# Software-pipeline rebalancing in a fused attention and adapter kernel: token transposes one stage earlier, per-side query/key hand-over, constant mixing moved forward

A Trainium2 kernel in raw Bass, reviewed for correctness before it was run.

## The reference

~~~python
import numpy as np
import jax
import jax.numpy as jnp
def _softmax(x, axis=-1):
    return jax.nn.softmax(x, axis=axis)
def _gelu(x):
    return jax.nn.gelu(x, approximate=True)
def _silu(x):
    return jax.nn.silu(x)
def _sigmoid(x):
    return jax.nn.sigmoid(x)
def _layernorm(x, axis=-1, eps=1e-05):
    m = jnp.mean(x, axis=axis, keepdims=True)
    v = jnp.var(x, axis=axis, keepdims=True)
    return (x - m) / jnp.sqrt(v + eps)
def _scatter_add(tgt, idx, src, axis=0):
    return tgt.at[idx].add(src)
def _segment_sum(src, seg, n):
    return jax.ops.segment_sum(src, seg, n)
kernel_name = 'mk_prb_d1_jaxref_r8_3bb996'
def setup_inputs(seed: int=0):
    np.random.seed(seed)
    _w = jnp.asarray
    def _L0_attn_setup():
        import jax, jax.numpy as jnp
        import numpy as np
        H = 8
        LN_EPS = 1e-05
        key = jax.random.key(seed)
        ks = jax.random.split(key, 4)
        B, S, D = (4, 256, 128)
        x = jax.random.normal(ks[0], (B, S, D), dtype=jnp.float32)
        sc = 1.0 / np.sqrt(D)
        Wq = jax.random.normal(ks[1], (D, D), dtype=jnp.float32) * sc
        Wk = jax.random.normal(ks[2], (D, D), dtype=jnp.float32) * sc
        Wv = jax.random.normal(ks[3], (D, D * H), dtype=jnp.float32) * sc
        return {'x': x, 'Wq': Wq, 'bq': jnp.zeros((D,), jnp.float32), 'Wk': Wk, 'bk': jnp.zeros((D,), jnp.float32), 'Wv': Wv, 'bv': jnp.zeros((D * H,), jnp.float32), 'gamma': jnp.ones((D,), jnp.float32), 'beta': jnp.zeros((D,), jnp.float32)}
    _L0_attn_in = _L0_attn_setup()
    def _L0_ffn_setup():
        import jax, jax.numpy as jnp
        import numpy as np
        key = jax.random.key(seed)
        k_x, k_W, k_b, k_ids, k_w = jax.random.split(key, 5)
        N_ADAPTERS, D_OUT, D_IN = (32, 128, 128)
        B, S = (2, 256)
        K = 8
        x = jax.random.normal(k_x, (B, S, D_IN), dtype=jnp.float32)
        W = jax.random.normal(k_W, (N_ADAPTERS, D_OUT, D_IN), dtype=jnp.float32)
        b = jax.random.normal(k_b, (N_ADAPTERS, D_OUT), dtype=jnp.float32)
        ids = jax.random.randint(k_ids, (K,), 0, N_ADAPTERS, dtype=jnp.int64)
        weights = jax.random.uniform(k_w, (K,), dtype=jnp.float32)
        return {'x': x, 'W': W, 'b': b, 'ids': ids, 'weights': weights}
    _L0_ffn_in = _L0_ffn_setup()
    _d = {'L0_attn_x': _L0_attn_in['x'], 'L0_attn_Wq': _L0_attn_in['Wq'], 'L0_attn_bq': _L0_attn_in['bq'], 'L0_attn_Wk': _L0_attn_in['Wk'], 'L0_attn_bk': _L0_attn_in['bk'], 'L0_attn_Wv': _L0_attn_in['Wv'], 'L0_attn_bv': _L0_attn_in['bv'], 'L0_attn_gamma': _L0_attn_in['gamma'], 'L0_attn_beta': _L0_attn_in['beta'], 'L0_ffn_W': _L0_ffn_in['W'], 'L0_ffn_b': _L0_ffn_in['b'], 'L0_ffn_ids': _L0_ffn_in['ids'], 'L0_ffn_weights': _L0_ffn_in['weights']}
    _x0 = _d['L0_attn_x']
    _d['L0_attn_x'] = jax.random.normal(jax.random.fold_in(jax.random.key(seed), 1), (16, 256, 128), dtype=_x0.dtype)
    del _x0
    return _d
def reference(L0_attn_x, L0_attn_Wq, L0_attn_bq, L0_attn_Wk, L0_attn_bk, L0_attn_Wv, L0_attn_bv, L0_attn_gamma, L0_attn_beta, L0_ffn_W, L0_ffn_b, L0_ffn_ids, L0_ffn_weights):
    def _L0_attn_ref(x, Wq, bq, Wk, bk, Wv, bv, gamma, beta):
        import jax, jax.numpy as jnp
        import numpy as np
        H = 8
        LN_EPS = 1e-05
        B, S, D = x.shape
        dk = D // H
        mu = jnp.mean(x, axis=-1, keepdims=True)
        var = jnp.mean(jnp.square(x - mu), axis=-1, keepdims=True)
        xn = (x - mu) * jax.lax.rsqrt(var + LN_EPS) * gamma + beta
        q = (xn @ Wq + bq).reshape(B, S, H, dk).transpose(0, 2, 1, 3)
        k = (xn @ Wk + bk).reshape(B, S, H, dk).transpose(0, 2, 1, 3)
        v = (xn @ Wv + bv).reshape(B, S, H, D).transpose(0, 2, 1, 3)
        scores = jnp.einsum('bhsd,bhtd->bhst', q, k) / jnp.sqrt(jnp.asarray(dk, x.dtype))
        p = jax.nn.softmax(scores, axis=-1)
        att = jnp.einsum('bhst,bhtd->bhsd', p, v)
        out = att.reshape(S, B, D, H).sum(axis=-1).reshape(B, S, D)
        return out
    def _L0_ffn_ref(x, W, b, ids, weights):
        import jax, jax.numpy as jnp
        import numpy as np
        Wsel = W[ids]
        bsel = b[ids]
        out = jnp.einsum('k,kod,bsd->bso', weights, Wsel, x)
        out = out + jnp.einsum('k,ko->o', weights, bsel)
        return out
    x = L0_attn_x
    xn = _layernorm(x, axis=-1)
    x = x + _L0_attn_ref(xn, L0_attn_Wq, L0_attn_bq, L0_attn_Wk, L0_attn_bk, L0_attn_Wv, L0_attn_bv, L0_attn_gamma, L0_attn_beta) + _L0_ffn_ref(xn, L0_ffn_W, L0_ffn_b, L0_ffn_ids, L0_ffn_weights)
    return x
_drawn_inputs = setup_inputs
def setup_inputs(seed=0):
    import zlib
    import numpy as np
    out = dict(_drawn_inputs(seed))
    spreads = {'L0_attn_bq': (0.0, 0.8),
     'L0_attn_bk': (0.0, 0.8),
     'L0_attn_bv': (0.0, 0.493),
     'L0_attn_gamma': (1.0, 0.6),
     'L0_attn_beta': (0.0, 0.546)}
    factors = {}
    for name, (base, spread) in spreads.items():
        noise = np.random.default_rng([zlib.crc32(name.encode()), seed]).standard_normal(out[name].shape)
        drawn = base * np.exp(spread * noise) if base else spread * noise
        out[name] = jnp.asarray(drawn.astype(out[name].dtype))
    for name, factor in factors.items():
        out[name] = (out[name] * factor).astype(out[name].dtype)
    return out
~~~

## The kernel before

This version passed the check below.

~~~python
from contextlib import ExitStack
import concourse.bass as bass
from concourse import mybir
F32 = mybir.dt.float32
BF16 = mybir.dt.bfloat16
I32 = mybir.dt.int32
ALU = mybir.AluOpType
ACT = mybir.ActivationFunctionType
AX = mybir.AxisListType
P = 128
EPS = 1e-5
RING = 4
LEAD_Z, LEAD_PROJ, LEAD_STACK, LEAD_MAX, LEAD_ROWS, LAG_OUT = 5, 4, 3, 2, 1, -1
def build(nc, x, Wq, bq, Wk, bk, Wv, bv, gamma, beta, W, b, ids, weights, out):
    B, S, D = x.shape
    HG = Wv.shape[1]
    H = HG // D
    DK = D // H
    G = D // H
    K = ids.shape[0]
    N_AD = W.shape[0]
    TT = S // P
    NT = B * TT
    C = D // G
    A = S // C
    STACK = 6 * DK
    ROWS = STACK + 2
    HALF = H // 2
    SCALE = float(DK) ** -0.5
    assert D == P and A == 32 and G * C == D and HALF * A == P and B % RING == 0
    scratch = nc.dram_tensor("parts_dram", (RING, 6, P * S), BF16, kind="Internal").ap()
    x_tiles = x.rearrange("b (t p) d -> p (b t) d", p=P)
    out_tiles = out.rearrange("b (t p) d -> p (b t) d", p=P)
    with ExitStack() as ctx:
        def sb(name, shape, dt=F32):
            return ctx.enter_context(nc.sbuf_tensor(name, shape, dt))
        def ps(name, shape, dt=F32):
            return ctx.enter_context(nc.psum_tensor(name, shape, dt))
        def sem(name):
            return ctx.enter_context(nc.semaphore(name))
        x_flat = sb("x_flat", [P, NT * D])
        x_sb = x_flat[:, :].rearrange("p (n d) -> p n d", d=D)
        wq_sb, wk_sb = sb("wq_sb", [P, D]), sb("wk_sb", [P, D])
        wq_ord, wk_ord = sb("wq_ord", [P, D]), sb("wk_ord", [P, D])
        wqg, wkg = sb("wqg", [P, D]), sb("wkg", [P, D])
        wv_sb = sb("wv_sb", [P, HG])
        bv_sb = sb("bv_sb", [1, HG])
        wsel = sb("wsel", [P, K, D])
        bsel = sb("bsel", [K, D])
        ids_sb, ids_col = sb("ids_sb", [1, K], I32), sb("ids_col", [K, 1], I32)
        mix_all = sb("mix_all", [P, K])
        mix_col = sb("mix_col", [K, 1])
        mix_rows = sb("mix_rows", [K, P])
        gamma_col, beta_col = sb("gamma_col", [P, 1]), sb("beta_col", [P, 1])
        bq_col, bk_col = sb("bq_col", [P, 1]), sb("bk_col", [P, 1])
        bias_qk = sb("bias_qk", [P, 2])
        ones = sb("ones", [P, P])
        warm = sb("warm", [P, 1])
        zeros = sb("zeros", [P, 2 * S])
        ident = sb("ident", [P, P])
        ident_bf = sb("ident_bf", [P, P], BF16)
        mix_ident = sb("mix_ident", [P, K, P])
        beta_bc = sb("beta_bc", [P, P])
        wv_sum = sb("wv_sum", [P, H * G])
        bv_sum = sb("bv_sum", [1, H * G])
        w_vy = sb("w_vy", [P, 2 * D])
        adapter_bias = sb("adapter_bias", [P, D])
        out_bias = sb("out_bias", [P, TT, D])
        bn = sb("bn", [P, NT, 6])
        mean_var = sb("mean_var", [P, NT * 2])
        var_in, std0, rstd0 = sb("var_in", [P, 2, NT]), sb("std0", [P, 2, NT]), sb("rstd0", [P, 2, NT])
        std, rstd = sb("std", [P, 2, NT]), sb("rstd", [P, 2, NT])
        rstd_flat = rstd[:, :, :].rearrange("p a n -> p (a n)")
        ratio = sb("ratio", [P, NT])
        z = sb("z", [P, RING, TT, D])
        zt_sb = sb("zt_sb", [P, RING, S])
        qk32 = sb("qk32", [P, 2, 2, S])
        rest = sb("rest", [P, 2, S])
        parts = sb("parts", [P, 2, 6, S], BF16)
        stack = sb("stack", [ROWS, RING, 2, H, S], BF16)
        nmax = sb("nmax", [P, 2, H * TT])
        nmax_parts = sb("nmax_parts", [P, 2, 2 * H * TT], BF16)
        nmax_rows = sb("nmax_rows", [2 * H * TT, 2, P], BF16)
        probs = sb("probs", [P, H, TT, S])
        values = sb("values", [P, RING, TT, H, 2 * G])
        adapters = sb("adapters", [P, RING, TT, D])
        att = sb("att", [P, 2, TT, C, 2 * G])
        rden = sb("rden", [P, 2, TT, C])
        normed = sb("normed", [P, 2, TT, D])
        summed = sb("summed", [P, 2, TT, D])
        result = sb("result", [P, 2, TT, D])
        max_ps = [ps(f"max_ps{i}", [P, TT, S]) for i in range(2)]
        exp_ps = [ps(f"exp_ps{i}", [P, TT, S]) for i in range(2)]
        out_ps = ps("out_ps", [P, 2 * S])
        zt_ps = ps("zt_ps", [P, 2 * S])
        qk_ps = ps("qk_ps", [P, 2, S])
        vy_ps = ps("vy_ps", [P, TT, 2 * D])
        nmax_ps = zt_ps[:, S:2 * S].bitcast(BF16)
        bias_ps = exp_ps[0][:, 0, 0:2]
        vbias_ps = exp_ps[0][:, 0, P:2 * P]
        abias_ps = exp_ps[0][:, 1, 0:P]
        adapt_ps = exp_ps[1][:, 0, 0:P]
        x_first, x_second, x_third = sem("x_first"), sem("x_second"), sem("x_third")
        ids_loaded, qk_loaded, v_loaded = sem("ids_loaded"), sem("qk_loaded"), sem("v_loaded")
        bias_loaded = sem("bias_loaded")
        mix_loaded, adapters_loaded, abias_loaded = sem("mix_loaded"), sem("adapters_loaded"), sem("abias_loaded")
        ones_ready, ident_ready, pool_setup, dve_setup = sem("ones_ready"), sem("ident_ready"), sem("pool_setup"), sem("dve_setup")
        var_ready, std_ready, wqk_ready, bias_ready = sem("var_ready"), sem("std_ready"), sem("wqk_ready"), sem("bias_ready")
        bias_in_psum, vbias_ready, mix_ready = sem("bias_in_psum"), sem("vbias_ready"), sem("mix_ready")
        mixed_in_psum, consts_ready = sem("mixed_in_psum"), sem("consts_ready")
        z_ready, zt_in_psum, zt_in_sbuf = sem("z_ready"), sem("zt_in_psum"), sem("zt_in_sbuf")
        qk_in_psum, qk_in_sbuf = sem("qk_in_psum"), sem("qk_in_sbuf")
        split_steps, parts_stored = sem("split_steps"), sem("parts_stored")
        stack_loaded = [sem(f"stack_loaded{i}") for i in range(RING)]
        rows_loaded = [sem(f"rows_loaded{i}") for i in range(RING)]
        max_scores, max_done, nmax_split = sem("max_scores"), sem("max_done"), sem("nmax_split")
        nmax_in_psum, nmax_in_sbuf = sem("nmax_in_psum"), sem("nmax_in_sbuf")
        exp_scores, exp_done, out_in_psum = sem("exp_scores"), sem("exp_done"), sem("out_in_psum")
        vy_in_psum, values_ready, adapters_ready = sem("vy_in_psum"), sem("values_ready"), sem("adapters_ready")
        att_ready, rden_ready, normed_ready = sem("att_ready"), sem("rden_ready"), sem("normed_ready")
        final_steps = sem("final_steps")
        stored = [sem(f"stored{i}") for i in range(2)]
        def steps(engine, step, before=()):
            def one(t, base):
                step(lambda lead: base + (t + lead), lambda lead: (t + lead) % RING,
                     lambda lead: not isinstance(base, int) or 0 <= t + lead < B)
            first = -LAG_OUT
            turns = (B - LEAD_Z - first) // RING
            for t in range(-LEAD_Z, first):
                for work in [w for at, w in before if at == t]:
                    work()
                one(t, 0)
            with engine.Fori(0, turns) as i:
                for t in range(first, first + RING):
                    one(t, i * RING)
            for t in range(first + turns * RING, B - LAG_OUT):
                one(t, 0)
        START = 16
        started = [out_in_psum, final_steps, exp_scores, exp_done, att_ready, *stack_loaded, *rows_loaded, *stored]
        def release(engine, semaphore, value, start=0):
            if not isinstance(value, int) or value > 0:
                engine.wait_ge(semaphore, value + start)
        STATS = [(0, TT), (TT, 4 * TT), (4 * TT, NT)]
        LOADS = 3
        def stack_count(n, s, more):
            return (n - s) * (LOADS * 16 // RING) + more * 16
        block = ctx.enter_context(nc.Block())
        @block.sync
        def _(sp):
            sp.dma_start(x_sb[:, 0:TT, :], x_tiles[:, 0:TT, :]).then_inc(x_first, 16)
            sp.dma_start(x_sb[:, TT:4 * TT, :], x_tiles[:, TT:4 * TT, :]).then_inc(x_second, 16)
            sp.dma_start(beta_col[:, :], beta.rearrange("(p a) -> p a", a=1)).then_inc(bias_loaded, 16)
            with nc.allow_non_contiguous_dma(reason="two vectors of 128 numbers, reordered"):
                for bias, col in ((bq, bq_col), (bk, bk_col)):
                    sp.dma_start(col[:, :], bias.rearrange("(h k a) -> k h a", k=DK, a=1)).then_inc(bias_loaded, 16)
            sp.dma_start(ids_sb[:, :], ids.rearrange("(a k) -> a k", a=1)).then_inc(ids_loaded, 16)
            sp.dma_start(ids_col[:, :], ids.rearrange("(k a) -> k a", a=1)).then_inc(ids_loaded, 16)
            sp.dma_start(wv_sb[:, :], Wv).then_inc(v_loaded, 16)
            sp.dma_start(bv_sb[:, :], bv.rearrange("(a n) -> a n", a=1)).then_inc(v_loaded, 16)
            sp.dma_start(x_sb[:, 4 * TT:NT, :], x_tiles[:, 4 * TT:NT, :]).then_inc(x_third, 16)
            sp.dma_start(mix_col[:, :], weights.rearrange("(k a) -> k a", a=1)).then_inc(mix_loaded, 16)
            sp.dma_start(mix_all[:, :], weights.rearrange("(a k) -> a k", a=1).to_broadcast([P, K]))\
              .then_inc(mix_loaded, 16)
            sp.wait_ge(ids_loaded, 32)
            for k in range(K):
                which = sp.value_load(ids_sb[0:1, k:k + 1], min_val=0, max_val=N_AD - 1)
                sp.dma_start(wsel[:, k, :], W[bass.ds(which, 1)].rearrange("n o i -> o (n i)"))\
                  .then_inc(adapters_loaded, 16)
            def step(batch, slot, runs):
                if runs(LEAD_STACK):
                    n, s = batch(LEAD_STACK), slot(LEAD_STACK)
                    release(sp, exp_scores, (n - RING + 1) * H, START)
                    sp.wait_ge(parts_stored, n * 16 + 16)
                    row = 0
                    for count in (3, 2, 1):
                        sp.dma_start(
                            stack[row:row + count * DK, s, :, :, :].rearrange("r a h s -> r a (h s)"),
                            scratch[s, 3 - count:3 + count, :].rearrange("(a r) (k n) -> (r k) a n", a=2, k=DK))\
                          .then_inc(stack_loaded[s], 16)
                        row += count * DK
                if runs(LEAD_ROWS):
                    n, s = batch(LEAD_ROWS), slot(LEAD_ROWS)
                    sp.wait_ge(nmax_in_sbuf, n + 1)
                    sp.dma_start(stack[STACK:ROWS, s, 0, :, :].rearrange("r h s -> r (h s)"),
                                 nmax_rows[:, s % 2, :]).then_inc(rows_loaded[s], 16)
                if runs(LEAD_PROJ):
                    n, s = batch(LEAD_PROJ), slot(LEAD_PROJ)
                    release(sp, stack_loaded[s], stack_count(n, s, 0), START)
                    sp.wait_ge(split_steps, n * 3 + 3)
                    sp.dma_start(scratch[s].rearrange("r (p s) -> p r s", p=P), parts[:, s % 2, :, :])\
                      .then_inc(parts_stored, 16)
                if runs(LAG_OUT):
                    n, s = batch(LAG_OUT), slot(LAG_OUT)
                    sp.wait_ge(final_steps, n * 2 + 2 + START)
                    sp.dma_start(out_tiles[:, bass.ds(n * TT, TT), :], result[:, s % 2, :, :])\
                      .then_inc(stored[s % 2], 16)
            steps(sp, step)
            for q in stored:
                sp.wait_ge(q, 16 * B // 2 + START)
        @block.gpsimd
        def _(pool):
            pool.memset(ident[:, :], 0.0).then_inc(pool_setup, 1)
            pool.memset(zeros[:, :], 0.0).then_inc(pool_setup, 1)
            pool.wait_ge(pool_setup, 2)
            pool.affine_select(out=ident[:, :], in_=ident[:, :], compare_op=ALU.not_equal, fill=1.0, base=0,
                               pattern=[[-1, P]], channel_multiplier=1).then_inc(ident_ready, 1)
            pool.wait_ge(ident_ready, 1)
            pool.tensor_tensor(ident_bf[:, :], ident[:, :], zeros[:, 0:P], ALU.add).then_inc(ident_ready, 1)
            pool.wait_ge(ident_ready, 2)
            pool.memset(stack[STACK:ROWS, 0, 1, :, :], 1.0).then_inc(pool_setup, 1)
            pool.wait_ge(pool_setup, 3)
            pool.wait_ge(ids_loaded, 32)
            pool.indirect_dma_start(bsel[:, :], None, b, bass.IndirectOffsetOnAxis(ap=ids_col[:, 0:1], axis=0))\
                .then_inc(abias_loaded, 16)
            def constants():
                pool.memset(values[:, :, :, :, G:2 * G], 1.0).then_inc(pool_setup, 1)
                for s in range(1, RING):
                    pool.wait_ge(pool_setup, 3 + s)
                    pool.memset(stack[STACK:ROWS, s, 1, :, :], 1.0).then_inc(pool_setup, 1)
                pool.wait_ge(pool_setup, 3 + RING)
            def step(batch, slot, runs):
                if runs(LEAD_ROWS):
                    n, s = batch(LEAD_ROWS), slot(LEAD_ROWS)
                    nmax_n = nmax[:, s % 2, :]
                    high, low = nmax_parts[:, s % 2, 0:H * TT], nmax_parts[:, s % 2, H * TT:2 * H * TT]
                    pool.wait_ge(max_done, n * H + H)
                    release(pool, nmax_in_psum, n - 1)
                    pool.tensor_tensor(high, nmax_n, zeros[:, 0:H * TT], ALU.add).then_inc(nmax_split, 1)
                    pool.wait_ge(nmax_split, n * 2 + 1)
                    pool.tensor_tensor(low, nmax_n, high, ALU.subtract).then_inc(nmax_split, 1)
                if runs(LEAD_PROJ):
                    n, s = batch(LEAD_PROJ), slot(LEAD_PROJ)
                    qk_n, none = qk32[:, s % 2, :, :], zeros[:, :].rearrange("p (a s) -> p a s", a=2)
                    low, middle, high = parts[:, s % 2, 0:6:5, :], parts[:, s % 2, 1:5:3, :], parts[:, s % 2, 2:4, :]
                    pool.wait_ge(qk_in_sbuf, n * 2 + 2)
                    release(pool, split_steps, n * 3)
                    pool.tensor_tensor(rest[:, :, :], qk_n, high, ALU.subtract).then_inc(split_steps, 1)
                    pool.wait_ge(split_steps, n * 3 + 1)
                    pool.tensor_tensor(middle, rest[:, :, :], none, ALU.add).then_inc(split_steps, 1)
                    pool.wait_ge(split_steps, n * 3 + 2)
                    pool.tensor_tensor(low, rest[:, :, :], middle, ALU.subtract).then_inc(split_steps, 1)
                if runs(LAG_OUT):
                    n, s = batch(LAG_OUT), slot(LAG_OUT)
                    summed_n = summed[:, s % 2, :, :].rearrange("p t d -> p (t d)")
                    pool.wait_ge(adapters_ready, n * TT + TT)
                    pool.wait_ge(normed_ready, n + 1)
                    pool.tensor_tensor(summed_n, normed[:, s % 2, :, :].rearrange("p t d -> p (t d)"),
                                       adapters[:, s, :, :].rearrange("p t d -> p (t d)"), ALU.add)\
                        .then_inc(final_steps, 1)
                    pool.wait_ge(final_steps, n * 2 + 1 + START)
                    release(pool, stored[s % 2], (n - s % 2) * 8, START)
                    pool.tensor_tensor(result[:, s % 2, :, :].rearrange("p t d -> p (t d)"), summed_n,
                                       x_flat[:, bass.ds(n * TT * D, TT * D)], ALU.add).then_inc(final_steps, 1)
            steps(pool, step, before=[(-LEAD_PROJ + 2, constants)])
        @block.scalar
        def _(act):
            act.dma_start(wq_sb[:, :], Wq).then_inc(qk_loaded, 16)
            act.dma_start(gamma_col[:, :], gamma.rearrange("(p a) -> p a", a=1)).then_inc(qk_loaded, 16)
            act.dma_start(wk_sb[:, :], Wk).then_inc(qk_loaded, 16)
            act.wait_ge(ones_ready, 1)
            nc.scalar.activation(warm[:, :], ones[:, 0:1], ACT.Sqrt)
            def roots(group):
                def work():
                    lo, hi = STATS[group]
                    act.wait_ge(var_ready, 2 * group + 2)
                    nc.scalar.activation(std0[:, :, lo:hi], var_in[:, :, lo:hi], ACT.Sqrt).then_inc(std_ready, 1)
                return work
            def step(batch, slot, runs):
                def exponentials(*heads):
                    for u in heads if runs(0) else ():
                        n = batch(0)
                        act.wait_ge(exp_scores, n * H + u + 1 + START)
                        if u % HALF == 0:
                            release(act, out_in_psum, n * 2 + (u // HALF - 1), START)
                        nc.scalar.activation(probs[:, u, :, :], exp_ps[u % 2][:, :, :], ACT.Exp, scale=SCALE)\
                          .then_inc(exp_done, 1)
                def tokens():
                    if runs(LEAD_PROJ):
                        n, s = batch(LEAD_PROJ), slot(LEAD_PROJ)
                        act.wait_ge(zt_in_psum, n + 1)
                        release(act, vy_in_psum, n - RING + 1)
                        nc.scalar.activation(zt_sb[:, s, :], zt_ps[:, 0:S], ACT.Copy).then_inc(zt_in_sbuf, 1)
                def queries_keys():
                    if runs(LEAD_PROJ):
                        n, s = batch(LEAD_PROJ), slot(LEAD_PROJ)
                        act.wait_ge(qk_in_psum, n + 1)
                        release(act, split_steps, (n - 2) * 3 + 1)
                        release(act, parts_stored, (n - 1) * 16)
                        if isinstance(n, int) and n == 0:
                            act.wait_ge(bias_ready, 1)
                        for side in range(2):
                            bias = bias_qk[:, side:side + 1]
                            nc.scalar.activation(qk32[:, s % 2, side, :], qk_ps[:, side, :], ACT.Identity, bias=bias)
                            nc.scalar.activation(parts[:, s % 2, 2 + side, :], qk_ps[:, side, :], ACT.Identity,
                                                 bias=bias).then_inc(qk_in_sbuf, 1)
                def maxima():
                    if runs(LEAD_ROWS):
                        n, s = batch(LEAD_ROWS), slot(LEAD_ROWS)
                        act.wait_ge(nmax_in_psum, n + 1)
                        if not isinstance(n, int) or n >= 2:
                            before = (s - 2) % RING
                            act.wait_ge(rows_loaded[before],
                                        n * (16 // RING) + (16 - (2 + before) * (16 // RING) + START))
                        nc.scalar.activation(nmax_rows[:, s % 2, :], nmax_ps[0:2 * H * TT, 0:P], ACT.Copy)\
                          .then_inc(nmax_in_sbuf, 1)
                def value_columns():
                    if runs(LEAD_ROWS):
                        n, s = batch(LEAD_ROWS), slot(LEAD_ROWS)
                        act.wait_ge(vy_in_psum, n + 1)
                        release(act, out_in_psum, n * 2 - 2 * (RING - 1), START)
                        for t in range(TT):
                            last = nc.scalar.activation(values[:, s, t, :, 0:G],
                                                        vy_ps[:, t, 0:D].rearrange("p (h g) -> p h g", g=G), ACT.Copy)
                        last.then_inc(values_ready, 1)
                tokens()
                exponentials(0)
                queries_keys()
                exponentials(1, 2)
                maxima()
                exponentials(3, 4)
                value_columns()
                exponentials(5, 6, 7)
            steps(act, step, before=[(-LEAD_Z, roots(0)), (-LEAD_Z + 1, roots(1)), (-LEAD_ROWS, roots(2))])
        @block.vector
        def _(dve):
            done = [0]
            def link(ins):
                done[0] += 1
                ins.then_inc(dve_setup, 1)
                dve.wait_ge(dve_setup, done[0])
            mv = mean_var[:, :].rearrange("p (n a) -> p n a", a=2)
            def statistics(group):
                lo, hi = STATS[group]
                dve.wait_ge((x_first, x_second, x_third)[group], 16)
                for n in range(lo, hi):
                    last = nc.vector.bn_stats(bn[:, n, :], x_sb[:, n, :])
                link(last)
                for n in range(lo, hi):
                    last = nc.vector.bn_aggr(mv[:, n, :], bn[:, n, :])
                link(last)
                nc.vector.tensor_scalar(var_in[:, 0, lo:hi], mv[:, lo:hi, 1], EPS, None, ALU.add).then_inc(var_ready, 1)
                nc.vector.tensor_scalar(var_in[:, 1, lo:hi], mv[:, lo:hi, 1], 1.0 + EPS, EPS * EPS,
                                        ALU.mult, ALU.add).then_inc(var_ready, 1)
            def deviations(group):
                lo, hi = STATS[group]
                v, s0, r0 = var_in[:, :, lo:hi], std0[:, :, lo:hi], rstd0[:, :, lo:hi]
                s1, r1 = std[:, :, lo:hi], rstd[:, :, lo:hi]
                dve.wait_ge(std_ready, group + 1)
                link(nc.vector.reciprocal(r0, s0))
                link(nc.vector.tensor_tensor(s1, v, r0, ALU.mult))
                link(nc.vector.tensor_tensor(s1, s1, s0, ALU.add))
                link(nc.vector.tensor_scalar(s1, s1, 0.5, None, ALU.mult))
                link(nc.vector.reciprocal(r1, s1))
                link(nc.vector.tensor_tensor(ratio[:, lo:hi], std[:, 1, lo:hi], rstd[:, 0, lo:hi], ALU.mult))
            def first():
                nc.vector.memset(ones[:, :], 1.0).then_inc(ones_ready, 1)
                statistics(0)
                dve.wait_ge(qk_loaded, 48)
                for w, ordered, scaled in ((wq_sb, wq_ord, wqg), (wk_sb, wk_ord, wkg)):
                    by_column = w[:, :].rearrange("p (h k) -> p k h", k=DK)
                    nc.vector.tensor_copy(ordered[:, :].rearrange("p (k h) -> p k h", k=DK), by_column)
                    nc.vector.tensor_scalar(scaled[:, :].rearrange("p (k h) -> p k h", k=DK), by_column,
                                            gamma_col[:, :], None, ALU.mult).then_inc(wqk_ready, 1)
                deviations(0)
            def second():
                dve.wait_ge(bias_in_psum, 1)
                dve.wait_ge(bias_loaded, 48)
                nc.vector.tensor_tensor(bias_qk[:, 0:1], bias_ps[:, 0:1], bq_col[:, :], ALU.add)
                nc.vector.tensor_tensor(bias_qk[:, 1:2], bias_ps[:, 1:2], bk_col[:, :], ALU.add).then_inc(bias_ready, 1)
                statistics(1)
                deviations(1)
            def third():
                dve.wait_ge(v_loaded, 32)
                link(nc.vector.tensor_reduce(wv_sum[:, :], wv_sb[:, :].rearrange("p (n j) -> p n j", j=H), AX.X, ALU.add))
                nc.vector.tensor_reduce(bv_sum[:, :], bv_sb[:, :].rearrange("p (n j) -> p n j", j=H), AX.X, ALU.add)
                nc.vector.tensor_scalar(w_vy[:, 0:D], wv_sum[:, :], gamma_col[:, :], None, ALU.mult)
                nc.vector.tensor_scalar(beta_bc[:, :], ones[:, :], beta_col[:, :], None, ALU.mult)
                dve.wait_ge(mix_loaded, 32)
                dve.wait_ge(ident_ready, 1)
                nc.vector.tensor_scalar(mix_rows[:, :], ones[0:K, :], mix_col[:, :], None, ALU.mult).then_inc(vbias_ready, 1)
                for k in range(K):
                    last = nc.vector.tensor_scalar(mix_ident[:, k, :], ident[:, :], mix_all[:, k:k + 1], None, ALU.mult)
                last.then_inc(mix_ready, 1)
                statistics(2)
            def fourth():
                deviations(2)
                dve.wait_ge(mixed_in_psum, 1)
                nc.vector.tensor_copy(w_vy[:, D:2 * D], adapt_ps)
                link(nc.vector.tensor_copy(adapter_bias[:, :], abias_ps))
                for t in range(TT):
                    for j in range(HALF):
                        q = slice(A * j, A * j + A)
                        head = (t * HALF + j) * G
                        last = nc.vector.tensor_tensor(
                            out_bias[q, t, :].rearrange("p (c g) -> p c g", g=G),
                            vbias_ps[q, head:head + G].rearrange("p (a g) -> p a g", a=1).to_broadcast([A, C, G]),
                            adapter_bias[q, :].rearrange("p (c g) -> p c g", g=G), ALU.add)
                last.then_inc(consts_ready, 1)
            def step(batch, slot, runs):
                def maxima(*heads):
                    n, s = batch(LEAD_MAX), slot(LEAD_MAX)
                    for u in heads if runs(LEAD_MAX) else ():
                        if u == 0:
                            release(dve, nmax_split, (n - 1) * 2)
                        dve.wait_ge(max_scores, n * H + u + 1)
                        nc.vector.tensor_reduce(nmax[:, s % 2, u * TT:(u + 1) * TT], max_ps[u % 2][:, :, :], AX.X,
                                                ALU.max, negate=True).then_inc(max_done, 1)
                def mixture(t):
                    n, s = batch(LEAD_ROWS), slot(LEAD_ROWS)
                    if runs(LEAD_ROWS):
                        if t == 0:
                            dve.wait_ge(values_ready, n + 1)
                            release(dve, final_steps, n * 2 - 2 * (RING - 1), START)
                        nc.vector.scalar_tensor_tensor(adapters[:, s, t, :], vy_ps[:, t, D:2 * D],
                                                       ratio[:, bass.ds(n * TT + t, 1)], out_bias[:, t, :],
                                                       ALU.mult, ALU.add).then_inc(adapters_ready, 1)
                def normalized():
                    n, s = batch(LEAD_Z), slot(LEAD_Z)
                    if runs(LEAD_Z):
                        release(dve, zt_in_psum, n - RING + 1)
                    for t in range(TT) if runs(LEAD_Z) else ():
                        tile = n * TT + t
                        nc.vector.tensor_scalar(z[:, s, t, :], x_flat[:, bass.ds(tile * D, D)],
                                                mean_var[:, bass.ds(tile * 2, 1)], rstd_flat[:, bass.ds(tile + NT, 1)],
                                                ALU.subtract, ALU.mult).then_inc(z_ready, 1)
                o, s = batch(LAG_OUT), slot(LAG_OUT)
                att_o, rden_o = att[:, s % 2, :, :, :], rden[:, s % 2, :, :]
                maxima(0, 1, 2)
                if runs(LAG_OUT):
                    dve.wait_ge(out_in_psum, o * 2 + 2 + START)
                    nc.vector.transpose(att_o.rearrange("p t c g -> p (t c) g"),
                                        out_ps[:, :].rearrange("p (t a c) -> p t c a", t=TT, c=C)).then_inc(att_ready, 1)
                maxima(3)
                if runs(LAG_OUT):
                    dve.wait_ge(att_ready, o + 1 + START)
                    nc.vector.reciprocal(rden_o, att_o[:, :, :, G]).then_inc(rden_ready, 1)
                maxima(4)
                if runs(LAG_OUT):
                    dve.wait_ge(rden_ready, o + 1)
                    release(dve, final_steps, o * 2 - 3, START)
                    nc.vector.tensor_tensor(
                        normed[:, s % 2, :, :].rearrange("p t (c g) -> p (t c) g", g=G),
                        att_o.rearrange("p t c g -> p (t c) g")[:, :, 0:G],
                        rden_o.rearrange("p t (c a) -> p (t c) a", a=1).to_broadcast([P, TT * C, G]),
                        ALU.mult).then_inc(normed_ready, 1)
                maxima(5)
                mixture(0)
                mixture(1)
                maxima(6)
                normalized()
                maxima(7)
            steps(dve, step, before=[(-LEAD_Z, first), (-LEAD_Z + 1, second), (-LEAD_MAX, third), (-LEAD_ROWS, fourth)])
        @block.tensor
        def _(pe):
            for q in started:
                pe.sem_inc(q, START)
            def biases():
                pe.wait_ge(wqk_ready, 2)
                pe.wait_ge(bias_loaded, 48)
                nc.tensor.matmul(bias_ps[:, 0:1], wq_ord[:, :], beta_col[:, :], start=True, stop=True)
                nc.tensor.matmul(bias_ps[:, 1:2], wk_ord[:, :], beta_col[:, :], start=True, stop=True)\
                  .then_inc(bias_in_psum, 1)
                pe.wait_ge(ident_ready, 2)
            def mixing():
                pe.wait_ge(bias_ready, 1)
                pe.wait_ge(vbias_ready, 1)
                nc.tensor.matmul(vbias_ps, beta_bc[:, :], wv_sum[:, :], start=True, stop=False)
                nc.tensor.matmul(vbias_ps, ones[0:1, :], bv_sum[:, :], start=False, stop=True)
                pe.wait_ge(abias_loaded, 16)
                nc.tensor.matmul(abias_ps, mix_rows[:, :], bsel[:, :], start=True, stop=True)
                pe.wait_ge(mix_ready, 1)
                pe.wait_ge(adapters_loaded, 16 * K)
                for k in range(K):
                    last = nc.tensor.matmul(adapt_ps, wsel[:, k, :], mix_ident[:, k, :], start=(k == 0), stop=(k == K - 1))
                last.then_inc(mixed_in_psum, 1)
            def step(batch, slot, runs):
                def pass1(u):
                    if runs(LEAD_MAX):
                        n, s = batch(LEAD_MAX), slot(LEAD_MAX)
                        if u == 0:
                            pe.wait_ge(stack_loaded[s], stack_count(n, s, LOADS) + START)
                        release(pe, max_done, n * H + u - 1)
                        for t in range(TT):
                            last = nc.tensor.matmul(max_ps[u % 2][:, t, :], stack[0:STACK, s, 0, u, t * P:(t + 1) * P],
                                                    stack[0:STACK, s, 1, u, :], start=True, stop=True)
                        last.then_inc(max_scores, 1)
                def pass2(u):
                    if runs(0):
                        n, s = batch(0), slot(0)
                        if u == 0:
                            pe.wait_ge(rows_loaded[s], (n - s) * (16 // RING) + 16 + START)
                        release(pe, exp_done, n * H + u - 1, START)
                        for t in range(TT):
                            last = nc.tensor.matmul(exp_ps[u % 2][:, t, :], stack[:, s, 1, u, t * P:(t + 1) * P],
                                                    stack[:, s, 0, u, :], start=True, stop=True)
                        last.then_inc(exp_scores, 1)
                def product(lead, group, t):
                    if runs(lead):
                        n, s = batch(lead), slot(lead)
                        if t == 0:
                            pe.wait_ge(exp_done, n * H + (group + 1) * HALF + START)
                        if group == 0 and t == 0:
                            pe.wait_ge(values_ready, n + 1)
                            release(pe, att_ready, n, START)
                        for j in range(HALF):
                            u = group * HALF + j
                            last = nc.tensor.matmul(out_ps[j * A:(j + 1) * A, group * S:(group + 1) * S],
                                                    values[:, s, t, u, :], probs[:, u, t, :],
                                                    start=(t == 0), stop=(t == TT - 1), skip_group_check=True)
                        if t == TT - 1:
                            last.then_inc(out_in_psum, 1)
                def transposes():
                    if runs(LEAD_PROJ):
                        n, s = batch(LEAD_PROJ), slot(LEAD_PROJ)
                        pe.wait_ge(z_ready, n * TT + TT)
                        release(pe, zt_in_sbuf, n)
                        release(pe, nmax_in_sbuf, n - RING + 1)
                        for t in range(TT):
                            last = nc.tensor.transpose(zt_ps[:, t * P:(t + 1) * P], z[:, s, t, :], ident[:, :])
                        last.then_inc(zt_in_psum, 1)
                def maxima():
                    if runs(LEAD_ROWS):
                        n, s = batch(LEAD_ROWS), slot(LEAD_ROWS)
                        pe.wait_ge(nmax_split, n * 2 + 2)
                        if isinstance(n, int):
                            pe.wait_ge(zt_in_sbuf, min(n + LEAD_PROJ - LEAD_ROWS + 1, B))
                        else:
                            pe.wait_ge(zt_in_sbuf, n + (LEAD_PROJ - LEAD_ROWS + 1))
                        nc.tensor.transpose(nmax_ps[0:2 * H * TT, 0:P], nmax_parts[:, s % 2, :], ident_bf[:, :])\
                          .then_inc(nmax_in_psum, 1)
                def queries_keys():
                    if runs(LEAD_PROJ):
                        n, s = batch(LEAD_PROJ), slot(LEAD_PROJ)
                        pe.wait_ge(zt_in_sbuf, n + 1)
                        release(pe, qk_in_sbuf, n * 2)
                        nc.tensor.matmul(qk_ps[:, 0, :], wqg[:, :], zt_sb[:, s, :], start=True, stop=True)
                        nc.tensor.matmul(qk_ps[:, 1, :], wkg[:, :], zt_sb[:, s, :], start=True, stop=True)\
                          .then_inc(qk_in_psum, 1)
                def values_adapters():
                    if runs(LEAD_ROWS):
                        n, s = batch(LEAD_ROWS), slot(LEAD_ROWS)
                        if isinstance(n, int) and n == 0:
                            pe.wait_ge(consts_ready, 1)
                            pe.wait_ge(pool_setup, 3 + RING)
                        release(pe, adapters_ready, n * TT)
                        for t in range(TT):
                            last = nc.tensor.matmul(vy_ps[:, t, :], zt_sb[:, s, t * P:(t + 1) * P], w_vy[:, :],
                                                    start=True, stop=True)
                        last.then_inc(vy_in_psum, 1)
                transposes()
                pass1(0), pass2(0)
                queries_keys()
                pass1(1), pass2(1)
                product(LAG_OUT, 1, 0)
                pass1(2), pass2(2)
                product(LAG_OUT, 1, 1)
                maxima()
                pass1(3), pass2(3)
                values_adapters()
                pass1(4), pass2(4)
                pass1(5), pass2(5)
                product(0, 0, 0)
                pass1(6), pass2(6)
                product(0, 0, 1)
                pass1(7), pass2(7)
            steps(pe, step, before=[(-LEAD_PROJ, biases), (-LEAD_ROWS, mixing)])
    return nc
_INS = ['L0_attn_x', 'L0_attn_Wq', 'L0_attn_bq', 'L0_attn_Wk', 'L0_attn_bk', 'L0_attn_Wv', 'L0_attn_bv',
        'L0_attn_gamma', 'L0_attn_beta', 'L0_ffn_W', 'L0_ffn_b', 'L0_ffn_ids', 'L0_ffn_weights']
_OUTS = [((16, 256, 128), 'float32')]
def kernel(**inputs):
    import numpy as _np
    import concourse.bacc as _bacc
    from concourse import mybir as _mybir
    from concourse.bass_utils import run_bass_kernel_spmd as _run
    nc = _bacc.Bacc("TRN2", target_bir_lowering=False, num_devices=1)
    arrays, args = {}, []
    for name in _INS:
        a = _np.ascontiguousarray(inputs[name])
        arrays[f"in_{name}_dram"] = a
        args.append(nc.dram_tensor(f"in_{name}_dram", a.shape, _mybir.dt.from_np(a.dtype), kind="ExternalInput").ap())
    for i, (shape, dtype) in enumerate(_OUTS):
        dt = _mybir.dt.from_np(_np.dtype(dtype))
        args.append(nc.dram_tensor(f"out_{i}_dram", shape, dt, kind="ExternalOutput").ap())
    build(nc, *args)
    r = _run(nc, [arrays], core_ids=[0])
    return r.results[0]["out_0_dram"]
~~~

## The change

The change shortens the critical path at the start of each pipeline step. The normalised tokens are transposed and evacuated at the end of the preceding step (`LEAD_Z`), so a step opens directly with its query and key projections. The projections are handed to ScalarE one side at a time, so biasing the queries overlaps the key matmul. The mixing of adapter constants moves one step earlier in the prologue, and the output products and VectorE work are reordered around the new places.

~~~diff
--- before.py
+++ after.py
@@ -274,22 +274,22 @@
                             release(act, out_in_psum, n * 2 + (u // HALF - 1), START)
                         nc.scalar.activation(probs[:, u, :, :], exp_ps[u % 2][:, :, :], ACT.Exp, scale=SCALE)\
                           .then_inc(exp_done, 1)
                 def tokens():
-                    if runs(LEAD_PROJ):
-                        n, s = batch(LEAD_PROJ), slot(LEAD_PROJ)
+                    if runs(LEAD_Z):
+                        n, s = batch(LEAD_Z), slot(LEAD_Z)
                         act.wait_ge(zt_in_psum, n + 1)
                         release(act, vy_in_psum, n - RING + 1)
                         nc.scalar.activation(zt_sb[:, s, :], zt_ps[:, 0:S], ACT.Copy).then_inc(zt_in_sbuf, 1)
                 def queries_keys():
                     if runs(LEAD_PROJ):
                         n, s = batch(LEAD_PROJ), slot(LEAD_PROJ)
-                        act.wait_ge(qk_in_psum, n + 1)
                         release(act, split_steps, (n - 2) * 3 + 1)
                         release(act, parts_stored, (n - 1) * 16)
                         if isinstance(n, int) and n == 0:
                             act.wait_ge(bias_ready, 1)
                         for side in range(2):
+                            act.wait_ge(qk_in_psum, n * 2 + side + 1)
                             bias = bias_qk[:, side:side + 1]
                             nc.scalar.activation(qk32[:, s % 2, side, :], qk_ps[:, side, :], ACT.Identity, bias=bias)
                             nc.scalar.activation(parts[:, s % 2, 2 + side, :], qk_ps[:, side, :], ACT.Identity,
                                                  bias=bias).then_inc(qk_in_sbuf, 1)
@@ -311,16 +311,16 @@
                         for t in range(TT):
                             last = nc.scalar.activation(values[:, s, t, :, 0:G],
                                                         vy_ps[:, t, 0:D].rearrange("p (h g) -> p h g", g=G), ACT.Copy)
                         last.then_inc(values_ready, 1)
+                queries_keys()
+                exponentials(0, 1, 2)
+                maxima()
+                exponentials(3)
+                value_columns()
+                exponentials(4, 5, 6)
                 tokens()
-                exponentials(0)
-                queries_keys()
-                exponentials(1, 2)
-                maxima()
-                exponentials(3, 4)
-                value_columns()
-                exponentials(5, 6, 7)
+                exponentials(7)
             steps(act, step, before=[(-LEAD_Z, roots(0)), (-LEAD_Z + 1, roots(1)), (-LEAD_ROWS, roots(2))])
         @block.vector
         def _(dve):
             done = [0]
@@ -381,10 +381,8 @@
                 for k in range(K):
                     last = nc.vector.tensor_scalar(mix_ident[:, k, :], ident[:, :], mix_all[:, k:k + 1], None, ALU.mult)
                 last.then_inc(mix_ready, 1)
                 statistics(2)
-            def fourth():
-                deviations(2)
                 dve.wait_ge(mixed_in_psum, 1)
                 nc.vector.tensor_copy(w_vy[:, D:2 * D], adapt_ps)
                 link(nc.vector.tensor_copy(adapter_bias[:, :], abias_ps))
                 for t in range(TT):
@@ -395,8 +393,10 @@
                             out_bias[q, t, :].rearrange("p (c g) -> p c g", g=G),
                             vbias_ps[q, head:head + G].rearrange("p (a g) -> p a g", a=1).to_broadcast([A, C, G]),
                             adapter_bias[q, :].rearrange("p (c g) -> p c g", g=G), ALU.add)
                 last.then_inc(consts_ready, 1)
+            def fourth():
+                deviations(2)
             def step(batch, slot, runs):
                 def maxima(*heads):
                     n, s = batch(LEAD_MAX), slot(LEAD_MAX)
                     for u in heads if runs(LEAD_MAX) else ():
@@ -424,9 +424,11 @@
                                                 mean_var[:, bass.ds(tile * 2, 1)], rstd_flat[:, bass.ds(tile + NT, 1)],
                                                 ALU.subtract, ALU.mult).then_inc(z_ready, 1)
                 o, s = batch(LAG_OUT), slot(LAG_OUT)
                 att_o, rden_o = att[:, s % 2, :, :, :], rden[:, s % 2, :, :]
-                maxima(0, 1, 2)
+                maxima(0, 1)
+                normalized()
+                maxima(2)
                 if runs(LAG_OUT):
                     dve.wait_ge(out_in_psum, o * 2 + 2 + START)
                     nc.vector.transpose(att_o.rearrange("p t c g -> p (t c) g"),
                                         out_ps[:, :].rearrange("p (t a c) -> p t c a", t=TT, c=C)).then_inc(att_ready, 1)
@@ -445,11 +447,9 @@
                         ALU.mult).then_inc(normed_ready, 1)
                 maxima(5)
                 mixture(0)
                 mixture(1)
-                maxima(6)
-                normalized()
-                maxima(7)
+                maxima(6, 7)
             steps(dve, step, before=[(-LEAD_Z, first), (-LEAD_Z + 1, second), (-LEAD_MAX, third), (-LEAD_ROWS, fourth)])
         @block.tensor
         def _(pe):
             for q in started:
@@ -509,10 +509,10 @@
                                                     start=(t == 0), stop=(t == TT - 1), skip_group_check=True)
                         if t == TT - 1:
                             last.then_inc(out_in_psum, 1)
                 def transposes():
-                    if runs(LEAD_PROJ):
-                        n, s = batch(LEAD_PROJ), slot(LEAD_PROJ)
+                    if runs(LEAD_Z):
+                        n, s = batch(LEAD_Z), slot(LEAD_Z)
                         pe.wait_ge(z_ready, n * TT + TT)
                         release(pe, zt_in_sbuf, n)
                         release(pe, nmax_in_sbuf, n - RING + 1)
                         for t in range(TT):
@@ -532,11 +532,11 @@
                     if runs(LEAD_PROJ):
                         n, s = batch(LEAD_PROJ), slot(LEAD_PROJ)
                         pe.wait_ge(zt_in_sbuf, n + 1)
                         release(pe, qk_in_sbuf, n * 2)
-                        nc.tensor.matmul(qk_ps[:, 0, :], wqg[:, :], zt_sb[:, s, :], start=True, stop=True)
-                        nc.tensor.matmul(qk_ps[:, 1, :], wkg[:, :], zt_sb[:, s, :], start=True, stop=True)\
-                          .then_inc(qk_in_psum, 1)
+                        for side, w in enumerate((wqg, wkg)):
+                            nc.tensor.matmul(qk_ps[:, side, :], w[:, :], zt_sb[:, s, :], start=True, stop=True)\
+                              .then_inc(qk_in_psum, 1)
                 def values_adapters():
                     if runs(LEAD_ROWS):
                         n, s = batch(LEAD_ROWS), slot(LEAD_ROWS)
                         if isinstance(n, int) and n == 0:
@@ -546,25 +546,25 @@
                         for t in range(TT):
                             last = nc.tensor.matmul(vy_ps[:, t, :], zt_sb[:, s, t * P:(t + 1) * P], w_vy[:, :],
                                                     start=True, stop=True)
                         last.then_inc(vy_in_psum, 1)
-                transposes()
+                queries_keys()
                 pass1(0), pass2(0)
-                queries_keys()
+                product(LAG_OUT, 1, 0)
                 pass1(1), pass2(1)
-                product(LAG_OUT, 1, 0)
+                product(LAG_OUT, 1, 1)
                 pass1(2), pass2(2)
-                product(LAG_OUT, 1, 1)
                 maxima()
                 pass1(3), pass2(3)
                 values_adapters()
                 pass1(4), pass2(4)
                 pass1(5), pass2(5)
                 product(0, 0, 0)
                 pass1(6), pass2(6)
                 product(0, 0, 1)
+                transposes()
                 pass1(7), pass2(7)
-            steps(pe, step, before=[(-LEAD_PROJ, biases), (-LEAD_ROWS, mixing)])
+            steps(pe, step, before=[(-LEAD_PROJ, biases), (-LEAD_MAX, mixing)])
     return nc
 _INS = ['L0_attn_x', 'L0_attn_Wq', 'L0_attn_bq', 'L0_attn_Wk', 'L0_attn_bk', 'L0_attn_Wv', 'L0_attn_bv',
         'L0_attn_gamma', 'L0_attn_beta', 'L0_ffn_W', 'L0_ffn_b', 'L0_ffn_ids', 'L0_ffn_weights']
 _OUTS = [((16, 256, 128), 'float32')]
~~~

## The check

The check is the build for the chip, then a run in the instruction-level simulator with its race detector on. The run must end, and the outputs must be finite and agree with the reference within bounds. The ways it can end:

A. it passes
B. a data race: two accesses to the same memory (SBUF, PSUM or DRAM) that nothing orders, a PSUM bank conflict among them
C. a semaphore race: a wait that different increments can meet, or an increment or clear that is not ordered with a wait and can change what the wait sees
D. deadlock or hang: instructions wait on each other for ever, whether the build finds the cycle, the simulator stops, or the run times out
E. NaN or inf turns up in an output or on the way
F. wrong values: finite, but they differ from the reference by more than the check allows
G. a read of memory that was never written or still holds another tile's data, or an access out of bounds
H. the build refuses the kernel: no space, an operand or instruction that the hardware rules do not allow, or a check of the builder such as low-precision accumulation
I. the chip stops the program with an error

## The review, before the run

**Schedule.** With B=16, `steps` runs t=-5..0 unrolled, 2×4 looped trips (t=1..8), then t=9..16. `transposes` and `tokens` now handle n=t+5, so the first of them runs at t=-5, one step earlier than before.

**`ident` at t=-5 (least trust).** Pool writes `ident` with a memset and `affine_select`, signalled by `ident_ready`. PE's only wait for it is `pe.wait_ge(ident_ready, 2)`, the last line of `biases`. That work is registered at `(-LEAD_PROJ, biases)`, which is t=-4.

Before the change the first transpose was also at t=-4, after `biases`. Now `transposes()` passes `runs(LEAD_Z)` at t=-5 and reads `ident[:, :]` after waiting only for `z_ready` ≥ 2; both `release` calls have non-positive values and vanish.

A transitive order does not exist either:
- `z_ready` comes from VectorE, which by then has waited on `x_first`, `qk_loaded`, `std_ready` and its own `dve_setup`.
- `std_ready` comes from ScalarE, which waited on `ones_ready` and `var_ready`, both from VectorE.
- VectorE's own `dve.wait_ge(ident_ready, 1)` is in `third`, at t=-2.

No chain leads back to Pool. Pool probably finishes first in time, since VectorE must wait for DMAs and a Sqrt, so the values would be right. The write and read remain unordered.

**`qk_ps`.** `[P, 2, S]` in fp32 is 2·256·4 = 2048 bytes, exactly one bank. The old code incremented `qk_in_psum` once, after both matmuls. Now each side increments, and ScalarE reads `qk_ps[:, 0, :]` at count 2n+1 while the matmul into `qk_ps[:, 1, :]` may still be writing. The bytes are disjoint, but bank and quadrants are the same, and PE and ScalarE are unordered. The Trainium skill's page "PSUM — Partial Sum Buffer" calls this a collision even at disjoint columns.

The rest of the kernel respects that rule. `mixture` waits for `values_ready` before reading the other half of `vy_ps`, and `mixing` waits for `bias_ready` before writing other columns of `exp_ps[0]`. The counts themselves are right: PE gives 2 per batch, ScalarE waits for 2n+1 and 2n+2, and PE's next batch waits for `qk_in_sbuf` ≥ 2n.

**`zt_ps` / `nmax_ps`, one bank.** Safe. Transposes of n=t+5 wait for `nmax_in_sbuf` ≥ t+2, which is this step's row copy. `maxima` for n=t+1 waits for `zt_in_sbuf` ≥ t+5, the preceding step's token copy.

**`zt_sb` ring.** Safe. Batch t+5 replaces t+1, and `tokens` waits for `vy_in_psum` ≥ t+2, which `values_adapters` of t+1 gives earlier in the same step.

**`z` ring.** Safe. `normalized` waits for `zt_in_psum` ≥ n-3.

**Prologue constants.** At t=-2 PE runs `mixing`, which needs `vbias_ready` and `mix_ready`; `third` gives both before it waits for `mixed_in_psum`. `consts_ready` comes before `values_adapters` at t=-1. `deviations(2)` at t=-1 precedes batch 4, the first that needs tiles 8 and above; `roots(2)` has its input from `statistics(2)` at t=-2.

**Deadlock.** None found. PE reaches `transposes` after pass2(6), while ScalarE reaches `tokens` after exponential 6. pass2(7) needs only exponential 5. VectorE's `normalized` follows maxima 0 and 1, which need only early pass1 results. `product(LAG_OUT, 1, 0)` needs exponential 7 of the preceding step, which ScalarE issues after `tokens`, with its scores already made.

**Output and probability banks.** `out_ps` stays guarded by `att_ready` and `out_in_psum`; the two halves of `probs` by `out_in_psum`.

**Numerics and build.** No arithmetic, shape, dtype or allocation changes; PSUM still uses eight banks.

Chances: A 5%, B 88%, C 1%, D 2%, E 0.5%, F 0.5%, G 2%, H 0.5%, I 0.5%.

Forecast: B

## The result

The version failed with a data race.

~~~text
RaceCondition: Single-core race (core 0)
READ(ident) without proper synchronization with prior op WRITE(ident) which is Pool instruction #8, but this READ is only synchronized with Pool instructions through #4.
Prior Instruction I-433 :  PL TensorScalarAffineSelect out=[dt.float32@ident_set:[[128, 128], [1, 128]]] in=[R[Pool_val_1065353216_434], dt.float32@ident_set:[[128, 128], [1, 128]]] base=0 pattern=[[-1, 128]] channel_multiplier=1 compare_op=AluOpType.not_equal fill_value=nan  update:S[ident_ready]++1
Current Instruction I-2324 :  PE Matmult wait:S[z_ready]>=2 out=[dt.float32@zt_ps_set:[[512, 128], [1, 128]]] in=[dt.float32@ident_set:[[128, 128], [1, 128]], dt.float32@z_set:[[1024, 128], [1, 128]]] start_tensor_calc=True stop_tensor_calc=True is_transpose=True tile_size=(128, 128) tile_position=(0, 0) 
~~~

## The repair

A later version passed the same check. Against the failing version:

~~~diff
--- before.py
+++ after.py
@@ -283,12 +283,12 @@
                 def queries_keys():
                     if runs(LEAD_PROJ):
                         n, s = batch(LEAD_PROJ), slot(LEAD_PROJ)
+                        act.wait_ge(qk_in_psum, n + 1)
                         release(act, split_steps, (n - 2) * 3 + 1)
                         release(act, parts_stored, (n - 1) * 16)
                         if isinstance(n, int) and n == 0:
                             act.wait_ge(bias_ready, 1)
                         for side in range(2):
-                            act.wait_ge(qk_in_psum, n * 2 + side + 1)
                             bias = bias_qk[:, side:side + 1]
                             nc.scalar.activation(qk32[:, s % 2, side, :], qk_ps[:, side, :], ACT.Identity, bias=bias)
                             nc.scalar.activation(parts[:, s % 2, 2 + side, :], qk_ps[:, side, :], ACT.Identity,
@@ -454,13 +454,13 @@
         def _(pe):
             for q in started:
                 pe.sem_inc(q, START)
+            pe.wait_ge(ident_ready, 2)
             def biases():
                 pe.wait_ge(wqk_ready, 2)
                 pe.wait_ge(bias_loaded, 48)
                 nc.tensor.matmul(bias_ps[:, 0:1], wq_ord[:, :], beta_col[:, :], start=True, stop=True)
                 nc.tensor.matmul(bias_ps[:, 1:2], wk_ord[:, :], beta_col[:, :], start=True, stop=True)\
                   .then_inc(bias_in_psum, 1)
-                pe.wait_ge(ident_ready, 2)
             def mixing():
                 pe.wait_ge(bias_ready, 1)
                 pe.wait_ge(vbias_ready, 1)
@@ -534,8 +534,8 @@
                         pe.wait_ge(zt_in_sbuf, n + 1)
                         release(pe, qk_in_sbuf, n * 2)
                         for side, w in enumerate((wqg, wkg)):
-                            nc.tensor.matmul(qk_ps[:, side, :], w[:, :], zt_sb[:, s, :], start=True, stop=True)\
-                              .then_inc(qk_in_psum, 1)
+                            last = nc.tensor.matmul(qk_ps[:, side, :], w[:, :], zt_sb[:, s, :], start=True, stop=True)
+                        last.then_inc(qk_in_psum, 1)
                 def values_adapters():
                     if runs(LEAD_ROWS):
                         n, s = batch(LEAD_ROWS), slot(LEAD_ROWS)
~~~

## Which parts matter

Each of these was run through the same check:

- the repair without its part at lines 463 to 463 (from `pe.wait_ge(ident_ready, 2)`) of the failing version: passed the check
- only the part of the repair at lines 457 to 457 (from `def biases():`) of the failing version: failed with a data race ("PsumBankConflict: PSUM bank conflict (core 0): Activation READ(qk_ps) and the earlier PE WRITE(qk_ps) both use PSUM bank 6, partitions 0-31, and nothing orders them: the earlier instruction is PE instruction #6 and engine Activation is only synchronized with PE instructions through #5. Two engines may not access one 2048-byte PSUM bank within the same 32-partition quadrant at the same time, reads included and whether or not their bytes overlap (here partitions 0-127 on PE and 0-127 on Activation): the bank is one single-ported RAM per partition and the h")
- the repair without its part at lines 286 to 286 (from `release(act, split_steps, (n - 2) * 3 + 1)`) of the failing version: failed with a data race ("PsumBankConflict: PSUM bank conflict (core 0): Activation READ(qk_ps) and the earlier PE WRITE(qk_ps) both use PSUM bank 6, partitions 0-31, and nothing orders them: the earlier instruction is PE instruction #6 and engine Activation is only synchronized with PE instructions through #4. Two engines may not access one 2048-byte PSUM bank within the same 32-partition quadrant at the same time, reads included and whether or not their bytes overlap (here partitions 0-127 on PE and 0-127 on Activation): the bank is one single-ported RAM per partition and the h")
- the repair without its part at lines 291 to 291 (from `act.wait_ge(qk_in_psum, n * 2 + side + 1)`) of the failing version: deadlocked ("DeadlockException: Deadlock detected! / simulate(): machine quiescent with 23 timeline(s) still parked — deadlock: /   core 0 I-1593: parked on SemWait { wait: SyncWait { sync_type: semaphore, id: 121, ant_name: Some("mixed_in_psum"), wait_mode: sem_ge_imm, wait_value: Some(1), wait_reg: None }, receive_overhead_ns: 7 }")
- the repair without its part at lines 537 to 538 (from `nc.tensor.matmul(qk_ps[:, side, :], w[:, :], zt_sb[:, s, :], start=Tru`) of the failing version: failed with a data race ("PsumBankConflict: PSUM bank conflict (core 0): Activation READ(qk_ps) and the earlier PE WRITE(qk_ps) both use PSUM bank 6, partitions 0-31, and nothing orders them: the earlier instruction is PE instruction #6 and engine Activation is only synchronized with PE instructions through #5. Two engines may not access one 2048-byte PSUM bank within the same 32-partition quadrant at the same time, reads included and whether or not their bytes overlap (here partitions 0-127 on PE and 0-127 on Activation): the bank is one single-ported RAM per partition and the h")
- only the part of the repair at lines 286 to 286 (from `release(act, split_steps, (n - 2) * 3 + 1)`) of the failing version: failed with a data race, as before

## Why

**The first fault: `ident`.** Pool builds the identity and signals it with `ident_ready`: 1 after the `affine_select`, 2 after `ident_bf`. PE has one wait for it, `pe.wait_ge(ident_ready, 2)`, the last line of `biases`, which `steps` runs at t=-4.

The change put `transposes()` under `if runs(LEAD_Z):` with `n, s = batch(LEAD_Z), slot(LEAD_Z)`. Batch 0 is now transposed at t=-5, before `biases`. There PE waits only for `z_ready` ≥ 0·2+2 = 2; the two `release` calls have values 0 and -3 and emit nothing. The reported Matmult carries exactly `wait:S[z_ready]>=2`.

The chain behind `z_ready` runs through VectorE, ScalarE and DMAs. VectorE's own wait for `ident_ready` comes at t=-2, in `third`. So PE is ordered with Pool only "through #4", while the `affine_select` is "Pool instruction #8".

**The second fault, hidden behind the first: `qk_ps`.** Its `[P, 2, S]` in fp32 takes 2·256·4 = 2048 bytes, one bank. The change raises `qk_in_psum` after each side. ScalarE's `act.wait_ge(qk_in_psum, n * 2 + side + 1)` therefore admits the read of side 0 while the side 1 matmul may be writing the same bank. With only the `ident_ready` wait added at the top of the PE block, the check stops at this bank conflict. PE "#5" and "#6" fit two transposes, two bias matmuls and two projections in that order, if only those are counted.

**What the repair does.**
- The `pe.wait_ge(ident_ready, 2)` ahead of every matmul and transpose on PE removes the `ident` race. It is a cure: PE's program order carries the wait to every transpose.
- Deleting the old wait in `biases` is tidying; the repair without that deletion passed.
- `act.wait_ge(qk_in_psum, n + 1)` before the loop, the deleted per-side wait and the single increment `last.then_inc(qk_in_psum, 1)` form one protocol. ScalarE now starts after both matmuls. This removes the overlap itself, so it is a cure too.

The runs show that these three edits belong together:
- Without the new wait, ScalarE has no wait on `qk_in_psum` left, and the conflict returns. "Through #4" fits the order that `bias_ready` gives at batch 0.
- Without the single increment, `n + 1` = 1 is met at batch 0 by the query matmul alone, and the conflict returns.
- Without deleting the per-side wait, it deadlocks. At t=-4 ScalarE's side 1 of batch 0 waits for `qk_in_psum` ≥ 2, but PE raises it once per batch. ScalarE's `tokens` for batch 1 stands later in that step. PE at t=-3 waits in `queries_keys` for `zt_in_sbuf` ≥ 2, which that `tokens` would give. PE never reaches `mixing` at t=-2, so VectorE, the one engine that waits on it, parks on `mixed_in_psum`, the semaphore in the message.

The earlier transposes and token copies, the reordered VectorE work and products, and the constants moved forward all remain in the version that passed. The early transpose only needed its wait.

**Not settled.** What the four earlier Pool instructions are is not shown. Keeping two increments per batch and waiting for `n * 2 + 2` before the loop should also cure `qk_ps`; not run. Nor is it shown whether the `ident` race would change a value.

## On a chip

Both can do harm, though nothing shown was run on a chip. For `ident`, the Trainium skill's architecture page says that engines are independent and that unsynchronised access to the same memory is a real hazard; the code suggests that Pool usually finishes before VectorE has its DMA data, so this one may seldom show. For `qk_ps`, the skill's PSUM page says that such an overlap raises `PSUM_COLLISION` (status 1004) and that colliding reads mostly return wrong data, even at disjoint columns.

## The review in hindsight

The review forecast B and named both faults that the runs show. The deciding step was to ask where PE first uses `ident` after the move, and to find its only wait one step later: "Now `transposes()` passes `runs(LEAD_Z)` at t=-5 and reads `ident[:, :]` after waiting only for `z_ready` ≥ 2". It then followed the chain behind `z_ready` through each engine instead of trusting that Pool would be early.

The `qk_ps` finding came from computing 2048 bytes and seeing one bank; the run with only the `ident` wait added confirms it. The orders it called safe (`zt_ps` against `nmax_ps`, the `zt_sb` and `z` rings, the prologue constants) are kept in the version that passed.

One sentence needs a limit. "No chain leads back to Pool" speaks of the waits behind `z_ready`; the tool's "only synchronized with Pool instructions through #4" shows that some earlier Pool work is ordered, by a route that is not shown. The conclusion stands, because the write is #8.

## What to carry to other kernels

When work moves to an earlier pipeline step, list every operand of its first instance, constants included, and find the wait on that same engine that precedes it; a wait buried in a one-off prologue function may now come too late. Before splitting a hand-over into finer pieces, compute the bytes: one engine must not write some columns of a PSUM bank while another reads other columns of it in the same 32-partition quadrant. When the number of increments per trip changes, change every wait on that semaphore with it: in the runs above, half of such an edit gave a conflict in one direction and a deadlock in the other. Expect a second fault behind the first message.
